# A change to a kernel

A Trainium2 kernel in raw Bass. Each change is traced through the code before it is run; then its result is given, and at the end why.

## The inputs

From the reference program:

~~~python
kernel_name = 'mk_sandwich_d2_jaxref_r8_45d5af'
~~~

The reference program's inputs, by name, type and shape:

~~~text
L0_attn_x: float32 [1, 2048, 256]
L0_attn_W_d_q: float32 [85, 256]
L0_attn_b_d_q: float32 [85]
L0_attn_q_norm_g: float32 [85]
L0_attn_q_norm_b: float32 [85]
L0_attn_W_u_q: float32 [256, 85]
L0_attn_b_u_q: float32 [256]
L0_attn_W_d_kv: float32 [136, 256]
L0_attn_b_d_kv: float32 [136]
L0_attn_kv_norm_g: float32 [128]
L0_attn_kv_norm_b: float32 [128]
L0_attn_W_u_kv: float32 [384, 128]
L0_attn_b_u_kv: float32 [384]
L0_attn_W_o: float32 [256, 256]
L0_attn_b_o: float32 [256]
L0_ffn_w_gate: int8 [256, 1024]
L0_ffn_w_up: int8 [256, 1024]
L0_ffn_w_down: int8 [1024, 256]
L0_ffn_s_gate: float32 [1024]
L0_ffn_s_up: float32 [1024]
L0_ffn_s_down: float32 [256]
L1_attn_w_qkv: float32 [768, 256]
L1_attn_b_qkv: float32 [768]
L1_attn_w_out: float32 [256, 256]
L1_attn_b_out: float32 [256]
L1_ffn_w_gate: int8 [256, 1024]
L1_ffn_w_up: int8 [256, 1024]
L1_ffn_w_down: int8 [1024, 256]
L1_ffn_s_gate: float32 [1024]
L1_ffn_s_up: float32 [1024]
L1_ffn_s_down: float32 [256]
~~~

## The kernel

This version passes the check below. Parts that the changes do not touch are left out, as marked.

~~~python
from contextlib import ExitStack
from collections import namedtuple
import numpy as np
import concourse.bass as bass
from concourse import mybir
ALU = mybir.AluOpType
ACT = mybir.ActivationFunctionType
AX = mybir.AxisListType
F32 = mybir.dt.float32
BF16 = mybir.dt.bfloat16
F16 = mybir.dt.float16
I8 = mybir.dt.int8
P = 128
T = 2048
C = 256
NT = T // P
KC = C // P
H = 16
DH = C // H
DQ = C // 3
DKV = C // 2
DN = DH // 2
DR = DH // 2
INTER = 1024
NI = INTER // P
EPS = 1e-5
CH = 512
NCH = T // CH
TPC = CH // P
HG = 4
NG = H // HG
Q_PARTS = (0, 0, 1, 1, 0, 2)
K_PARTS = (0, 1, 0, 1, 2, 0)
NSTACK = DH * len(Q_PARTS)
NM = 3
KROWS = NSTACK + NM
VW = DH + 1
MASKED = -3.0e38
SCALE = 1.0 / DH ** 0.5
COLS = {"q_g": 0, "q_b": 1, "kv_g": 2, "kv_b": 3, "b_uq": 4, "b_uq_swap": 6, "b_kn": 8, "b_kr": 9,
        "b_qk1": 10, "s_gate": (14, 30), "s_up": (22, 38),
        "cos": 46, "sin": 48}
NCOLS = 50
ROWS = {"b_down": (0, DQ + DKV), "b_v": ((213, 256), (725, 256)), "b_o": ((469, 256), (981, 256)),
        "s_down": ((1237, 256), (1493, 256)), "cos": (1749, 256), "sin": (2005, 256)}
NROWS = 2261
RING = 3
SLOTS = 3
PE_LAT, SEM_NS, DVE_NS, LOAD_NS = 130, 60, 66, 20000
LEAD = 50
Step = namedtuple("Step", "kind n g Q h r c kt off first last hp ring k j sel", defaults=(None,) * 14)
def plan_attention():
# ... lines 53 to 69 left out
    while yt < n_steps:
# ... lines 71 to 90 left out
        _, ready, kind = min(ready_now) if ready_now else min(cand, key=lambda x: (x[1], x[0]))
        pe = max(pe, ready)
        if kind == "S":
# ... lines 94 to 100 left out
            s_done += width // P
            last = si == len(s_units) or s_units[si][0] != n
            order.append(Step("S", n, g, Q, h=h, r=r, c=c, last=last, ring=ring))
            ring += 1
            if last:
# ... lines 106 to 108 left out
        elif kind == "MT":
# ... lines 110 to 112 left out
            ring_free[ring % RING] = dve + SEM_NS
            order.append(Step("MT", mt, g, Q, ring=ring))
            ring += 1
            m_rows[mt] = dve + 2800
            mt += 1
        elif kind == "YT":
# ... lines 119 to 121 left out
            ring_free[ring % RING] = dve + SEM_NS
            order.append(Step("YT", yt, g, Q, ring=ring))
            ring += 1
            yt += 1
        elif kind == "T":
# ... lines 127 to 133 left out
            pair_free[k % 2] = act + SEM_NS
            last = i == len(kts[n]) - 1 and hp == 1
            order.append(Step("T", n, g, Q, kt=kt, off=off, hp=hp, k=k, j=ti // 2, first=diag, last=last))
            k += 1
            if hp == 1:
# ... lines 139 to 146 left out
        else:
# ... lines 148 to 152 left out
            pe += 4 * (CH - off) / 2.4 * 1.08
            last = i == len(kts[n]) - 1
            order.append(Step("PV", n, g, Q, kt=kt, off=off, first=i == 0, last=last, j=pi,
                              sel=sel_used if diag else None))
            if last:
                act = max(act, pe + PE_LAT) + 480
# ... lines 159 to 161 left out
def build_program(nc, D, out):
    STEPS, ORDER = plan_attention()
    NSTEP = len(STEPS)
    RING_N = sum(1 for o in ORDER if o.ring is not None)
    T_N = sum(1 for o in ORDER if o.kind == "T")
    PV_N = sum(1 for o in ORDER if o.kind == "PV")
    SEL_N = max(o.sel for o in ORDER if o.kind == "PV" and o.sel is not None)
    MT_RING = {o.n: o.ring for o in ORDER if o.kind == "MT"}
    YT_RING = {o.n: o.ring for o in ORDER if o.kind == "YT"}
    LAST_T = {o.g: o.k for o in ORDER if o.kind == "T"}
    LAST_PV = {o.g: o.j for o in ORDER if o.kind == "PV"}
    with ExitStack() as ctx:
        def sb(name, shape, dt):
            return ctx.enter_context(nc.sbuf_tensor(name, shape, dt))
        def sem(name):
            return ctx.enter_context(nc.semaphore(name))
        X = sb("X", [P, NT, C], F32)
# ... lines 179 to 181 left out
        region_p = sb("region_p", [P, SLOTS * HG * CH], F32)
        q_stack = sb("q_stack", [P, 2, HG, T], BF16)
        k_stack = sb("k_stack", [P, 2, HG, T], BF16)
        w_attn = sb("w_attn", [P, 2048], F32)
        w_ffn = sb("w_ffn", [P, 3 * KC * INTER], BF16)
# ... lines 187 to 195 left out
        y_chunk = sb("y_chunk", [P, 2, CH], F32)
        m_tile = sb("m_tile", [P, 2, HG * TPC, NCH], F32)
        neg_max = sb("neg_max", [P, 2, HG * TPC], F32)
        m_rem = sb("m_rem", [P, 2, HG * TPC], F32)
# ... lines 200 to 207 left out
        ps = ctx.enter_context(nc.psum_tensor("ps", [P, 8, 512], F32))
        XT = region_a[:].rearrange("p (k t) -> p k t", k=KC)
        Y = region_a[:].rearrange("p (i c) -> p i c", i=NT)
        x16 = region_a[:].bitcast(F16).rearrange("p (s k t) -> p s k t", s=2, k=KC)
        V = region_v[:].rearrange("p (i c) -> p i c", i=NT)
        v_stage = region_vst[:].rearrange("p (b i h w) -> p b i h w", b=2, i=NT, h=HG)
        probs = region_p[:].rearrange("p (s h q) -> p s h q", s=SLOTS, h=HG)
        A = region_p[:, 0:NT * C].rearrange("p (i c) -> p i c", i=NT)
        c_down = region_p[:, 0:NT * (DQ + DKV)].rearrange("p (i c) -> p i c", i=NT)
        q_flat = q_stack[:].rearrange("p b h t -> p (b h t)").bitcast(F32)
        cq_t, ckv_t = (q_flat[:, i * T:(i + 1) * T] for i in (2, 3))
        y_t = q_flat[:, 0:2 * CH].rearrange("p (b k t) -> p b k t", b=2, k=KC * 2)
        gate_r = region_v[:, 0:2 * CH].rearrange("p (s t) -> p s t", s=2)
        fuse_r = region_v[:, 2 * CH:5 * CH].rearrange("p (s t) -> p s t", s=3)
        frem_r = region_v[:, 5 * CH:8 * CH].rearrange("p (s t) -> p s t", s=3)
        flo_r = region_vst[:, 0:3 * CH // 2].bitcast(BF16).rearrange("p (s t) -> p s t", s=3)
        fuse_hi = fuse_r.bitcast(BF16).rearrange("p s (t two) -> p s t two", two=2)[:, :, :, 1]
        frem_hi = frem_r.bitcast(BF16).rearrange("p s (t two) -> p s t two", two=2)[:, :, :, 1]
        w_down = w_attn[:, 0:KC * 213].rearrange("p (k c) -> p k c", k=KC)
        w_kr = w_attn[:, 426:426 + KC * DR].rearrange("p (k c) -> p k c", k=KC)
        w_uq = w_attn[0:DQ, 506:762]
        w_uq_swap = w_attn[0:DQ, 762:1018]
        w_kn = w_attn[:, 1018:1146]
        w_v0 = w_attn[:, 1146:1402]
        w_qkv = w_attn[:, 0:KC * 3 * C].rearrange("p (k c) -> p k c", k=KC)
        w_o = w_attn[:, 1536:2048].rearrange("p (k c) -> p k c", k=KC)
        w_gate, w_up = (w_ffn[:, i * KC * INTER:(i + 1) * KC * INTER].rearrange("p (k c) -> p k c", k=KC)
                        for i in range(2))
        w_dn = w_ffn[:, 2 * KC * INTER:].rearrange("p (k c) -> p k c", k=NI)
        psT = ps[:, 0:4, :].rearrange("p (b h) q -> p b h q", b=2)
        RING0, PV_BANK = 4, 7
        def col(name, width=1, n=P, layer=None, at=0):
            c = COLS[name] if layer is None else COLS[name][layer]
            return cols[0:n, c + at:c + at + width]
        def row(name, layer=None):
            a, n = ROWS[name] if layer is None else ROWS[name][layer]
            return rows[:, a:a + n]
        consts_in = sem("consts_in")
        x_in = [sem(f"x_in{i}") for i in range(4)]
        w_in = [sem(f"w_in{L}") for L in range(2)]
        wraw_in = [sem(f"wraw_in{L}") for L in range(2)]
        wffn_done = [sem(f"wffn_done{L}") for L in range(2)]
        setup_done = sem("setup_done")
        ones_done = sem("ones_done")
        out_stored = sem("out_stored")
        def Sems(stage, *names):
            return namedtuple(stage, names)(*[sem(f"{stage}_{n}") for n in names])
        TURN_IN = ("stats_done", "std_done", "rstd_done", "normed", "added")
        TURN_OUT = ("stats2", "var2", "std2", "rstd2", "xhat", "tpose", "moved_a", "moved_v")
        turn = [Sems(f"turn{k}", *(TURN_IN if k > 0 else ()), *(TURN_OUT if k < 4 else ())) for k in range(5)]
        SPLIT = ("u_ps", "val", "hi", "rem", "mid", "lo", "v_ps", "v_sb")
        proj = [Sems("proj0", *SPLIT, "rot", "down_ps", "down_sb", "stat", "var", "std", "rstd", "z", "zt_ps", "zq_sb",
                     "zkv_sb"), Sems("proj1", *SPLIT)]
        parts_stored = [[sem(f"parts_stored{L}{b}") for b in range(3)] for L in range(2)]
        stack_in = [[sem(f"stack{L}{b}") for b in range(2)] for L in range(2)]
        s = Sems("att", "ring_filled", "ring_free", "negmax", "mparts", "t_filled", "exp_done", "selected",
                 "pv_done", "y_evac", "rcp", "v_staged", "v_ones")
        mrows_in = [sem(f"mrows_in{i}") for i in range(2)]
        MROWS_N = 16 * HG * (NSTEP // 2)
        oproj = [Sems(f"oproj{L}", "yt_ps", "yt_sb", "o_ps", "o_sb", "st") for L in range(2)]
        ffn = [Sems(f"ffn{L}", "gu_ps", "gate", "fuse", "rem", "lo", "down", "evac", "st") for L in range(2)]
        UNITS = [
            [("kr", 0, c) for c in range(NCH)] + [("q", 0, c) for c in range(NCH)]
            + [("kn", 0, c) for c in range(NCH)] + [("q", 1, c) for c in range(NCH)],
            [("qk", m, c) for m in (0, 2, 1, 3) for c in range(NCH)],
        ]
        NU = 16
        VU = NT // 2
        EARLY = (12, 8)
        def v_after(L, u):
            if u < EARLY[L]:
                return range(0)
            n = VU // (NU - EARLY[L])
            return range((u - EARLY[L]) * n, (u - EARLY[L] + 1) * n)
        part_dram = {"q": D["q_parts"], "kn": D["kn_parts"], "kr": D["kr_parts"]}
        def unit_rows(L, u):
            kind, m, c = UNITS[L][u]
            return DR if kind == "kr" else P
        def unit_dram(L, u):
            kind, m, c = UNITS[L][u]
            if kind == "qk":
                t, m = (D["q_parts"], m) if m < 2 else (D["k_parts"], m - 2)
            else:
                t = part_dram[kind]
            n = unit_rows(L, u)
            return t[:, m * P:m * P + n, c * CH:(c + 1) * CH].rearrange("s r t -> r s t")
        block = ctx.enter_context(nc.Block())
        @block.sync
        def _(sp):
            xin = D["x"].rearrange("(i p) c -> p i c", p=P)
            for g in range(4):
                sp.dma_start(X[:, 4 * g:4 * g + 4, :], xin[:, 4 * g:4 * g + 4, :]).then_inc(x_in[g], 16)
            for L in range(2):
                def stack_dmas(g):
                    b = g % 2
                    hs = slice(g * HG * DH, (g + 1) * HG * DH)
                    dmas = []
                    for k, part in enumerate(Q_PARTS):
                        dmas.append((q_stack[DH * k:DH * (k + 1), b, :, :],
                                     D["q_parts"][part, hs, :].rearrange("(h d) t -> d h t", h=HG)))
                    for k, part in enumerate(K_PARTS):
                        if L == 0:
                            src = D["kn_parts"][part, g * HG * DN:(g + 1) * HG * DN, :]
                            dmas.append((k_stack[DH * k:DH * k + DN, b, :, :], src.rearrange("(h d) t -> d h t", h=HG)))
                            if g < 2:
                                dmas.append((k_stack[DH * k + DN:DH * (k + 1), b, :, :],
                                             D["kr_parts"][part, :, :].rearrange("d (o t) -> d o t", o=1)
                                             .broadcast_to([DR, HG, T])))
                        else:
                            dmas.append((k_stack[DH * k:DH * (k + 1), b, :, :],
                                         D["k_parts"][part, hs, :].rearrange("(h d) t -> d h t", h=HG)))
                    return dmas
                def load(b, dma):
                    sp.dma_start(dma[0], dma[1]).then_inc(stack_in[L][b], 16)
                stack0 = stack_dmas(0)
                for u in range(NU):
                    sp.wait_ge(proj[L].lo, u + 1)
                    n = unit_rows(L, u)
                    sp.dma_start(unit_dram(L, u), parts[0:n, u % 3, :, :]).then_inc(parts_stored[L][u % 3], 16)
                    if u == EARLY[L]:
                        for b in range(3):
                            sp.wait_ge(parts_stored[L][b], 16 * ((EARLY[L] - b + 2) // 3))
                    if u >= EARLY[L]:
                        for dma in stack0[:-(-len(stack_dmas(0)) // (NU - EARLY[L]))]:
                            load(0, dma)
                            stack0.remove(dma)
                if L == 0:
                    sp.wait_ge(proj[L].v_ps, VU)
                for dma in stack_dmas(1):
                    load(1, dma)
                for b in range(3):
                    sp.wait_ge(parts_stored[L][b], 16 * ((NU - b + 2) // 3))
                queue = []
                for o in ORDER:
                    if o.kind == "MT":
                        sp.wait_ge(s.ring_free, L * RING_N + o.ring + 1)
                        for h in range(HG):
                            dst = q_stack[NSTACK:KROWS, o.g % 2, h, o.Q * CH:(o.Q + 1) * CH].rearrange(
                                "m (r t) -> m r t", r=TPC)
                            src = m_rows[h * NM * TPC:(h + 1) * NM * TPC, o.n % 2, :]
                            sp.dma_start(dst, src).then_inc(mrows_in[o.n % 2], 16)
                    if o.kind == "T" and o.k == LAST_T[o.g] and o.g + 2 < NG:
                        sp.wait_ge(s.t_filled, L * T_N + o.k + 1)
                        queue = [(o.g % 2, dma) for dma in stack_dmas(o.g + 2)]
                    elif queue and o.kind == "T":
                        load(*queue.pop(0))
            for g in range(4):
                sp.wait_ge(turn[4].added, 4 * g + 4)
                sp.dma_start(out.rearrange("(i p) c -> p i c", p=P)[:, 4 * g:4 * g + 4, :],
                             X[:, 4 * g:4 * g + 4, :]).then_inc(out_stored, 16)
            sp.wait_ge(out_stored, 64)
        @block.gpsimd
        def _(pool):
            def load_weights(L):
                if L == 0:
                    pool.dma_start(w_down, D["w_down"]).then_inc(w_in[0], 16)
                    pool.dma_start(w_kr, D["w_kr"]).then_inc(w_in[0], 16)
                    pool.dma_start(w_uq, D["w_uq"]).then_inc(w_in[0], 16)
                    pool.dma_start(w_uq_swap, D["w_uq_swap"]).then_inc(w_in[0], 16)
                    pool.dma_start(w_kn, D["w_kn"]).then_inc(w_in[0], 16)
                    pool.dma_start(w_v0, D["w_v0"]).then_inc(w_in[0], 16)
                else:
                    pool.wait_ge(oproj[0].o_ps, NT // 2)
                    pool.dma_start(w_qkv, D["w_qkv"]).then_inc(w_in[1], 16)
                pool.dma_start(w_o, D["w_o"][L]).then_inc(w_in[L], 16)
            def load_ffn(L):
                if L == 1:
                    pool.wait_ge(wffn_done[0], 3)
                raw = w_raw[:].bitcast(mybir.dt.int32).rearrange("p (s c) -> p s c", s=3)
                for s, name in enumerate(("w_gate", "w_up", "w_dn")):
                    pool.dma_start(raw[:, s, :], D[name][L]).then_inc(wraw_in[L], 16)
            pool.dma_start(cols[:], D["cols"]).then_inc(consts_in, 16)
            pool.dma_start(rows[:], D["rows"].broadcast_to([P, NROWS])).then_inc(consts_in, 16)
            pool.dma_start(ident[:], D["ident"]).then_inc(consts_in, 16)
            pool.dma_start(ident_bf[:], D["ident_bf"]).then_inc(consts_in, 16)
            pool.dma_start(causal[:], D["causal"]).then_inc(consts_in, 16)
            load_weights(0)
            load_ffn(0)
            nc.gpsimd.memset(k_stack[NSTACK:KROWS, :, :, :], 1.0).then_inc(ones_done, 1)
            pool.wait_ge(ones_done, 1)
            def split_lo(L, u):
                n = unit_rows(L, u)
                pool.wait_ge(proj[L].mid, u + 1)
                nc.gpsimd.tensor_tensor(parts[0:n, u % 3, 2, :], rem[0:n, u % 2, :], parts[0:n, u % 3, 1, :],
                                        ALU.subtract).then_inc(proj[L].lo, 1)
            def add_residual(k, i):
                pool.wait_ge(turn[k].normed, i + 1)
                nc.gpsimd.tensor_tensor(X[:, i, :], X[:, i, :], A[:, i, :], ALU.add).then_inc(turn[k].added, 1)
            def stage_ones(L):
                nc.gpsimd.memset(v_stage[:, :, :, :, DH:VW], 1.0).then_inc(s.v_ones, 1)
            for L in range(2):
                if L == 0:
                    stage_ones(0)
                for u in range(NU):
                    split_lo(L, u)
                pool.wait_ge(proj[L].v_sb, VU)
                if L == 1:
                    stage_ones(1)
                def stage_values(g):
                    nc.gpsimd.tensor_copy(v_stage[:, g % 2, :, :, 0:DH],
                                          V[:, :, g * HG * DH:(g + 1) * HG * DH].rearrange("p i (h d) -> p i h d", h=HG)
                                          ).then_inc(s.v_staged, 1)
                stage_values(0)
                stage_values(1)
                for o in ORDER:
                    if o.kind == "S" and o.last:
                        nm, mr = (m[:, o.n % 2, :].rearrange("p (h r) -> p h r", h=HG) for m in (neg_max, m_rem))
                        mp = m_parts[:, o.n % 2, 0:NM * HG * TPC].rearrange("p (h s r) -> p s h r", s=NM, h=HG)
# ... lines 416 to 425 left out
                        nc.gpsimd.tensor_tensor(mp[:, 2, :, :], mr, mp[:, 1, :, :], ALU.subtract).then_inc(s.mparts, 1)
                    if o.kind == "T" and o.first and o.hp == 1:
                        pool.wait_ge(s.exp_done, L * T_N + o.k + 1)
                        blk = probs[:, o.j % SLOTS, :, o.off:o.off + P]
                        nc.gpsimd.affine_select(out=blk, in_=blk, compare_op=ALU.is_ge, fill=0.0, base=0,
                                                pattern=[[0, HG], [1, P]], channel_multiplier=-1
                                                ).then_inc(s.selected, 1)
                    if o.kind == "PV" and o.j == LAST_PV[o.g] and o.g + 2 < NG:
                        pool.wait_ge(s.pv_done, L * PV_N + o.j + 1)
                        stage_values(o.g + 2)
                if L == 0:
                    load_weights(1)
                for i in range(NT):
                    add_residual(1 + 2 * L, i)
                for u in range(NCH * NI):
                    pool.wait_ge(ffn[L].rem, u + 1)
                    if u >= 3:
# ... lines 443 to 450 left out
        def _(act):
            def turn_scalar(k):
# ... lines 453 to 460 left out
                for u in range(NT // 2):
                    act.wait_ge(tn.tpose, u + 1)
                    src = ps[:, u % 4, :].rearrange("p (k t) -> p k t", k=KC)
                    if k % 2 == 0:
                        nc.scalar.copy(XT[:, :, u * 2 * P:(u + 1) * 2 * P], src).then_inc(tn.moved_a, 1)
                    else:
                        nc.scalar.copy(x16[:, 0, :, u * 2 * P:(u + 1) * 2 * P], src).then_inc(tn.moved_a, 1)
            def convert_ffn(L):
                act.wait_ge(wraw_in[L], 48)
                if L == 1:
                    act.wait_ge(ffn[0].down, NCH * NI)
                n = KC * INTER
                for k in range(3):
                    nc.scalar.copy(w_ffn[:, k * n:(k + 1) * n], w_raw[:, k * n:(k + 1) * n]).then_inc(wffn_done[L], 1)
            def split_hi(L, u):
                n = unit_rows(L, u)
                act.wait_ge(proj[L].val, u + 1)
                if u >= 3:
                    act.wait_ge(parts_stored[L][u % 3], 16 * (u // 3))
                nc.scalar.copy(parts[0:n, u % 3, 0, :], val[0:n, u % 2, :]).then_inc(proj[L].hi, 1)
            def split_mid(L, u):
                n = unit_rows(L, u)
                act.wait_ge(proj[L].rem, u + 1)
                nc.scalar.copy(parts[0:n, u % 3, 1, :], rem[0:n, u % 2, :]).then_inc(proj[L].mid, 1)
            act.wait_ge(setup_done, 3)
            for L in range(2):
                turn_scalar(2 * L)
                convert_ffn(L)
                if L == 0:
                    p = proj[0]
                    act.wait_ge(p.stat, 2 * NT)
                    nc.scalar.activation(std[:], mv[:, :, :, 1], ACT.Sqrt, bias=eps[:]).then_inc(p.std, 1)
                    for g in range(NCH):
                        act.wait_ge(p.zt_ps, g + 1)
                        nc.scalar.activation(cq_t[0:DQ, g * CH:(g + 1) * CH], ps[0:DQ, 4 + 2 * (g % 2), :], ACT.Identity,
                                             scale=col("q_g", n=DQ), bias=col("q_b", n=DQ)).then_inc(p.zq_sb, 1)
                for u in range(NU):
                    split_hi(L, u)
                    if u > 0:
# ... lines 500 to 530 left out
        def _(dve):
            def stats_of(src, i, which, after, done):
                nc.vector.bn_stats(stats[:, i, which, :], src).then_inc(after, 1)
                dve.wait_ge(after, i + 1)
                nc.vector.bn_aggr(mv[:, i, which, :], stats[:, i, which, :]).then_inc(done, 1)
            def turn_vector(k):
                tn = turn[k]
# ... lines 538 to 564 left out
            def unit_value(L, u):
                p = proj[L]
                kind, m, c = UNITS[L][u]
                n = unit_rows(L, u)
                dve.wait_ge(p.u_ps, u + 1)
                if u >= 2:
                    dve.wait_ge(p.rem, u - 1)
                dst = val[0:n, u % 2, :]
                b = 2 * (u % 2)
                bias = {"kr": col("b_kr", n=n), "q": col("b_uq", at=m), "kn": col("b_kn"),
                        "qk": col("b_qk1", at=m)}[kind]
                nc.vector.tensor_scalar(dst, ps[0:n, b, :], bias, None, ALU.add).then_inc(p.val, 1)
            def unit_rem(L, u):
                p = proj[L]
                n = unit_rows(L, u)
                dve.wait_ge(p.hi, u + 1)
                if u >= 2:
                    dve.wait_ge(p.lo, u - 1)
                nc.vector.tensor_tensor(rem[0:n, u % 2, :], val[0:n, u % 2, :], parts[0:n, u % 3, 0, :],
                                        ALU.subtract).then_inc(p.rem, 1)
            def v_value(L, v):
                dve.wait_ge(proj[L].v_ps, v + 1)
                for t in range(2):
                    ins = nc.vector.tensor_tensor(V[:, 2 * v + t, :], ps[:, 6 + v % 2, t * C:(t + 1) * C],
                                                  row("b_v", L), ALU.add)
                ins.then_inc(proj[L].v_sb, 1)
# ... lines 591 to 594 left out
            for L in range(2):
# ... lines 596 to 608 left out
                if L == 0:
                    for i in range(NT):
# ... lines 611 to 615 left out
                        dve.wait_ge(p.down_sb, i + 1)
                        for w, cs in enumerate((slice(0, DQ), slice(DQ, DQ + DKV))):
                            nc.vector.bn_stats(stats[:, i, w, :], c_down[:, i, cs]).then_inc(p.var, 1)
                        dve.wait_ge(p.var, 2 * i + 2)
# ... lines 620 to 624 left out
                    for i in range(NT):
                        for w, cs in enumerate((slice(0, DQ), slice(DQ, DQ + DKV))):
                            nc.vector.tensor_scalar(c_down[:, i, cs], c_down[:, i, cs], mv[:, i, w, 0:1],
                                                    rstd[:, i, w:w + 1], ALU.subtract, ALU.mult).then_inc(p.z, 1)
                    for g in range(NCH):
                        dve.wait_ge(p.zt_ps, g + 1)
                        nc.vector.tensor_scalar(ckv_t[:, g * CH:(g + 1) * CH], ps[:, 5 + 2 * (g % 2), :], col("kv_g"),
                                                col("kv_b"), ALU.mult, ALU.add).then_inc(p.zkv_sb, 1)
                for u in range(NU):
                    unit_value(L, u)
                    if u > 0:
                        unit_rem(L, u - 1)
                    for v in v_after(L, u):
                        v_value(L, v)
                unit_rem(L, NU - 1)
                base = L * RING_N
                for o in ORDER:
                    if o.kind == "S":
                        n = CH if o.c < o.Q else P * (o.r + 1)
                        if o.h == o.r == o.c == 0 and o.n >= 2:
                            dve.wait_ge(s.negmax, L * NSTEP + o.n - 1)
                        dve.wait_ge(s.ring_filled, base + o.ring + 1)
# ... lines 647 to 654 left out
                    if o.kind == "MT":
                        dve.wait_ge(s.ring_filled, base + o.ring + 1)
                        if o.n >= 2:
                            dve.wait_ge(mrows_in[o.n % 2], L * MROWS_N + 16 * HG * (o.n // 2))
                        src = ps[0:NM * HG * TPC, RING0 + o.ring % RING, 0:P // 2].bitcast(BF16)
                        nc.vector.tensor_copy(m_rows[:, o.n % 2, :], src).then_inc(s.ring_free, 1)
                    if o.kind == "YT":
                        dve.wait_ge(s.ring_filled, base + o.ring + 1)
                        y4 = ps[:, RING0 + o.ring % RING, :].rearrange("p (r h w) -> p r h w", r=TPC, h=HG)
                        if o.n >= 1:
                            dve.wait_ge(s.ring_free, base + YT_RING[o.n - 1] + 1)
                        nc.vector.reciprocal(recip[:], y4[:, :, :, DH]).then_inc(s.rcp, 1)
                        dve.wait_ge(s.rcp, L * NSTEP + o.n + 1)
                        dst = Y[:, TPC * o.Q:TPC * (o.Q + 1), o.g * HG * DH:(o.g + 1) * HG * DH]
                        nc.vector.tensor_tensor(dst.rearrange("p r (h d) -> p r h d", h=HG), y4[:, :, :, 0:DH],
                                                recip[:].rearrange("p r (h o) -> p r h o", o=1)
                                                .broadcast_to([P, TPC, HG, DH]), ALU.mult).then_inc(s.ring_free, 1)
                q = oproj[L]
                for u in range(NT // 2):
# ... lines 674 to 682 left out
                def down_out(c):
                    dve.wait_ge(f.down, NI * (c + 1))
                    for t in range(TPC):
                        i = TPC * c + t
                        nc.vector.tensor_tensor(A[:, i, :], ps[:, 4 + t, 0:C], row("s_down", L),
                                                ALU.mult).then_inc(f.evac, 1)
                    for t in range(TPC):
                        i = TPC * c + t
                        dve.wait_ge(f.evac, i + 1)
                        stats_of(A[:, i, :], i, 0, f.st, turn[2 + 2 * L].stats_done)
                for u in range(NCH * NI):
                    c, i = divmod(u, NI)
                    dve.wait_ge(f.gate, u + 1)
# ... lines 696 to 700 left out
                    nc.vector.tensor_tensor(frem_r[:, u % 3, :], fuse_r[:, u % 3, :], fuse_hi[:, u % 3, :],
                                            ALU.subtract).then_inc(f.rem, 1)
                    if i == 2 and c > 0:
                        down_out(c - 1)
                down_out(NCH - 1)
            turn_vector(4)
        @block.tensor
        def _(pe):
            def turn_tensor(k):
                tn = turn[k]
                for u in range(NT // 2):
# ... lines 712 to 722 left out
                    ins.then_inc(tn.tpose, 1)
            def mm(o, a, b, first, last):
                return pe.matmul(o, a, b, start=first, stop=last)
            def unit_products(L, u):
                p = proj[L]
                kind, m, c = UNITS[L][u]
                b = 2 * (u % 2)
                cs = slice(c * CH, (c + 1) * CH)
                if u >= 2:
                    pe.wait_ge(p.val, u - 1)
                if kind == "kr":
                    for kc in range(KC):
                        ins = mm(ps[0:DR, b, :], w_kr[:, kc, :], XT[:, kc, cs], kc == 0, kc == KC - 1)
                elif kind == "q":
                    pe.wait_ge(p.zq_sb, c + 1)
                    pe.wait_ge(p.rot, 6)
                    ins = mm(ps[:, b, :], w_uq[:, m * P:(m + 1) * P], cq_t[0:DQ, cs], True, True)
                elif kind == "kn":
                    pe.wait_ge(p.zkv_sb, c + 1)
                    ins = mm(ps[:, b, :], w_kn, ckv_t[:, cs], True, True)
                else:
                    for kc in range(KC):
                        ins = mm(ps[:, b, :], w_qkv[:, kc, m * P:(m + 1) * P], XT[:, kc, cs], kc == 0, kc == KC - 1)
                ins.then_inc(p.u_ps, 1)
            def v_products(L, v):
                p = proj[L]
                if L == 0 and v == 0:
                    pe.wait_ge(p.zkv_sb, NCH)
                if v >= 2:
                    pe.wait_ge(p.v_sb, v - 1)
                for t in range(2):
                    ts = slice((2 * v + t) * P, (2 * v + t + 1) * P)
                    o = ps[:, 6 + v % 2, t * C:(t + 1) * C]
                    if L == 0:
                        if v < 2:
                            pe.wait_ge(p.zq_sb, NCH)
                        ins = mm(o, ckv_t[:, ts], w_v0, True, True)
                    else:
                        for kc in range(KC):
                            ins = mm(o, XT[:, kc, ts], w_qkv[:, kc, 2 * C:3 * C], kc == 0, kc == KC - 1)
                ins.then_inc(p.v_ps, 1)
            pe.wait_ge(consts_in, 80)
            pe.wait_ge(setup_done, 3)
            pe.wait_ge(ones_done, 1)
            for L in range(2):
                p = proj[L]
                turn_tensor(2 * L)
                pe.wait_ge(turn[2 * L].moved_a, NT // 2)
                pe.wait_ge(w_in[L], 16 * (7 if L == 0 else 2))
                if L == 0:
                    for i in range(NT):
                        if i >= 2:
                            pe.wait_ge(p.down_sb, i - 1)
                        for kc in range(KC):
                            ins = mm(ps[:, 4 + i % 2, 0:DQ + DKV], XT[:, kc, i * P:(i + 1) * P], w_down[:, kc, :],
                                     kc == 0, kc == KC - 1)
                        ins.then_inc(p.down_ps, 1)
                    unit_products(0, 0)
                    unit_products(0, 1)
                    pe.wait_ge(p.down_sb, NT)
                    for g in range(NCH):
                        if g >= 2:
                            pe.wait_ge(p.zq_sb, g - 1)
                            pe.wait_ge(p.zkv_sb, g - 1)
                        b = 4 + 2 * (g % 2)
                        for t in range(TPC):
                            i = TPC * g + t
                            pe.wait_ge(p.z, 2 * i + 2)
                            pe.transpose(ps[0:DQ, b, t * P:(t + 1) * P], c_down[:, i, 0:DQ], ident[:])
                            ins = pe.transpose(ps[:, b + 1, t * P:(t + 1) * P], c_down[:, i, DQ:DQ + DKV], ident[:])
                        ins.then_inc(p.zt_ps, 1)
                    first = 2
                else:
                    first = 0
                for u in range(first, NU):
                    unit_products(L, u)
                    for v in v_after(L, u):
                        v_products(L, v)
                pe.wait_ge(p.val, NU)
                pe.wait_ge(p.v_sb, VU)
                seen = set()
                stepped = set()
                for o in ORDER:
                    if o.ring is not None and o.ring >= RING:
                        pe.wait_ge(s.ring_free, L * RING_N + o.ring - RING + 1)
                    if o.kind == "S":
                        if o.g not in seen:
                            seen.add(o.g)
                            n_dma = [len(Q_PARTS) + len(K_PARTS) * (2 if L == 0 and g < 2 else 1) for g in (o.g % 2, o.g)]
                            pe.wait_ge(stack_in[L][o.g % 2], 16 * (n_dma[0] if o.g < 2 else sum(n_dma)))
                        n = CH if o.c < o.Q else P * (o.r + 1)
                        bank = ps[:, RING0 + o.ring % RING, :]
                        ins = mm(bank[:, 0:n], q_stack[0:NSTACK, o.g % 2, o.h, o.Q * CH + o.r * P:o.Q * CH + (o.r + 1) * P],
                                 k_stack[0:NSTACK, o.g % 2, o.h, o.c * CH:o.c * CH + n], True, o.c < o.Q)
                        if o.c == o.Q:
                            ins = mm(bank[:, n - P:n], ident_bf[:], causal[:], False, True)
                        ins.then_inc(s.ring_filled, 1)
                    if o.kind == "MT":
                        pe.wait_ge(s.mparts, 4 * (L * NSTEP + o.n + 1))
                        pe.transpose(ps[:, RING0 + o.ring % RING, 0:P // 2].bitcast(BF16),
                                     m_parts[:, o.n % 2, :], ident_bf[:]).then_inc(s.ring_filled, 1)
                    if o.kind == "T":
                        if o.n not in stepped:
                            stepped.add(o.n)
                            pe.wait_ge(mrows_in[o.n % 2], L * MROWS_N + 16 * HG * (o.n // 2 + 1))
                        if o.k >= 2:
                            pe.wait_ge(s.exp_done, L * T_N + o.k - 1)
                        for h in range(2):
                            hh = 2 * o.hp + h
                            ins = mm(psT[:, o.k % 2, h, o.off:CH],
                                     k_stack[0:KROWS, o.g % 2, hh, o.kt * P:(o.kt + 1) * P],
                                     q_stack[0:KROWS, o.g % 2, hh, o.Q * CH + o.off:(o.Q + 1) * CH], True, True)
                        ins.then_inc(s.t_filled, 1)
                    if o.kind == "PV":
                        if o.sel is not None:
                            pe.wait_ge(s.selected, L * SEL_N + o.sel)
                        else:
                            pe.wait_ge(s.exp_done, L * T_N + 2 * o.j + 2)
                        if o.first:
                            pe.wait_ge(s.v_staged, L * NG + o.g + 1)
                            if o.n == 0:
                                pe.wait_ge(s.v_ones, L + 1)
                            if o.n > 0:
                                pe.wait_ge(s.y_evac, L * NSTEP + o.n)
                        for h in range(HG):
                            ins = mm(ps[32 * h:32 * h + VW, PV_BANK, o.off:CH], v_stage[:, o.g % 2, o.kt, h, :],
                                     probs[:, o.j % SLOTS, h, o.off:CH], o.first, o.last)
                        ins.then_inc(s.pv_done, 1)
                    if o.kind == "YT":
# ... lines 852 to 859 left out
                def o_transpose(u):
                    if u >= 2:
                        pe.wait_ge(q.yt_sb, u - 1)
                    for t in range(2):
                        for kc in range(KC):
                            ins = pe.transpose(ps[:, u % 2, (2 * t + kc) * P:(2 * t + kc + 1) * P],
                                               Y[:, 2 * u + t, kc * P:(kc + 1) * P], ident[:])
                    ins.then_inc(q.yt_ps, 1)
# ... lines 868 to 883 left out
                def down(u):
                    c, i = divmod(u, NI)
                    pe.wait_ge(f.lo, u + 1)
                    if i == 0 and c > 0:
                        pe.wait_ge(f.evac, TPC * c)
                    for t in range(TPC):
                        for k, part in enumerate((fuse_hi, frem_hi, flo_r)):
                            ins = mm(ps[:, 4 + t, 0:C], part[:, u % 3, t * P:(t + 1) * P], w_dn[:, i, :],
                                     i == 0 and k == 0, i == NI - 1 and k == 2)
                    ins.then_inc(f.down, 1)
                for u in range(NCH * NI):
                    c, i = divmod(u, NI)
                    if u >= 2:
                        pe.wait_ge(f.fuse, u - 1)
                    for w, bank in ((w_gate, u % 2), (w_up, 2 + u % 2)):
                        for kc in range(KC):
                            for k in range(2):
                                ins = mm(ps[:, bank, :], w[:, kc, i * P:(i + 1) * P],
                                         x16[:, k, kc, c * CH:(c + 1) * CH], kc == 0 and k == 0,
                                         kc == KC - 1 and k == 1)
                    ins.then_inc(f.gu_ps, 1)
                    if u >= 2:
                        down(u - 2)
                down(NCH * NI - 2)
                down(NCH * NI - 1)
def kernel(**inputs):
    import concourse.bacc as bacc
    from concourse.bass_utils import run_bass_kernel_spmd
    w = {k: np.asarray(v) for k, v in inputs.items()}
    swap = np.arange(C).reshape(H, DH).copy()
    swap[:, DN:] = np.roll(swap[:, DN:], DR // 2, axis=1)
    swap = swap.reshape(-1)
    inv_freq = (np.float32(1.0 / 10000.0) ** (np.arange(0, DR, 2, dtype=np.float32) / np.float32(DR))).astype(np.float32)
    freqs = np.arange(H, dtype=np.float32)[:, None] * inv_freq[None, :]
    cos, sin = np.cos(freqs).astype(np.float32), np.sin(freqs).astype(np.float32)
    cos_row = np.concatenate([np.ones((H, DN), np.float32), cos, cos], axis=1).reshape(-1)
    sin_row = np.concatenate([np.zeros((H, DN), np.float32), sin, -sin], axis=1).reshape(-1)
    def tiles(a):
        return np.ascontiguousarray(a.reshape(-1, P, a.shape[1]).transpose(1, 0, 2))
    u_kv = w["L0_attn_W_u_kv"].reshape(H, DN + DH, DKV)
    b_ukv = w["L0_attn_b_u_kv"].reshape(H, DN + DH)
    cols = np.zeros((P, NCOLS), np.float32)
    cols[:DQ, 0], cols[:DQ, 1] = w["L0_attn_q_norm_g"], w["L0_attn_q_norm_b"]
    cols[:, 2], cols[:, 3] = w["L0_attn_kv_norm_g"], w["L0_attn_kv_norm_b"]
    cols[:, 4:6] = w["L0_attn_b_u_q"].reshape(2, P).T
    cols[:, 6:8] = w["L0_attn_b_u_q"][swap].reshape(2, P).T
    cols[:, 8] = b_ukv[:, :DN].reshape(-1)
    cols[0:DR, 9] = w["L0_attn_b_d_kv"][DKV:]
    cols[:, 46:48], cols[:, 48:50] = cos_row.reshape(2, P).T, sin_row.reshape(2, P).T
    cols[:, 10:14] = w["L1_attn_b_qkv"][:2 * C].reshape(4, P).T
    for L in range(2):
        cols[:, COLS["s_gate"][L]:COLS["s_gate"][L] + NI] = w[f"L{L}_ffn_s_gate"].reshape(NI, P).T
        cols[:, COLS["s_up"][L]:COLS["s_up"][L] + NI] = w[f"L{L}_ffn_s_up"].reshape(NI, P).T
    rows = np.concatenate([w["L0_attn_b_d_q"], w["L0_attn_b_d_kv"][:DKV], b_ukv[:, DN:].reshape(-1), w["L0_attn_b_o"],
                           w["L1_attn_b_qkv"][2 * C:], w["L1_attn_b_out"], w["L0_ffn_s_down"],
                           w["L1_ffn_s_down"], cos_row, sin_row]).reshape(1, NROWS)
    bf = mybir.dt.np(BF16)
    arrays = {
# ... lines 942 to 948 left out
        "w_uq_swap": np.ascontiguousarray(w["L0_attn_W_u_q"][swap].T),
        "w_kn": np.ascontiguousarray(u_kv[:, :DN].reshape(H * DN, DKV).T),
        "w_v0": np.ascontiguousarray(u_kv[:, DN:].reshape(H * DH, DKV).T),
        "w_qkv": tiles(w["L1_attn_w_qkv"].T),
        "w_o": np.stack([tiles(w["L0_attn_W_o"].T), tiles(w["L1_attn_w_out"].T)]),
# ... lines 954 to 957 left out
    D = {k: nc.dram_tensor(f"in_{k}", v.shape, mybir.dt.from_np(v.dtype), kind="ExternalInput").ap()
         for k, v in arrays.items()}
    for name, n in (("q_parts", C), ("k_parts", C), ("kn_parts", H * DN), ("kr_parts", DR)):
        D[name] = nc.dram_tensor(name, (3, n, T), BF16, kind="Internal").ap()
    out = nc.dram_tensor("out_dram", (T, C), F32, kind="ExternalOutput").ap()
# ... lines 963 to 966 left out
~~~

## The check

Each version is built for the chip and then run in the instruction-level simulator with its race detector on. The run must end, and the outputs must be finite and agree with the reference within bounds. A version can fail by a data race, a semaphore race, a deadlock, NaN or inf, wrong values, a read of memory that it has not written, or a refusal by the build. The simulator fills memory that was never written with NaN and refuses most reads of bytes that still belong to an earlier tile.

## Change 1, to the kernel above

~~~diff
--- before.py
+++ after.py
@@ -260,6 +260,7 @@
                      "zkv_sb"), Sems("proj1", *SPLIT)]
         parts_stored = [[sem(f"parts_stored{L}{b}") for b in range(3)] for L in range(2)]
         stack_in = [[sem(f"stack{L}{b}") for b in range(2)] for L in range(2)]
+        stack_half = [sem(f"stack_half{L}") for L in range(2)]
         s = Sems("att", "ring_filled", "ring_free", "negmax", "mparts", "t_filled", "exp_done", "selected",
                  "pv_done", "y_evac", "rcp", "v_staged", "v_ones")
         mrows_in = [sem(f"mrows_in{i}") for i in range(2)]
@@ -267,9 +268,8 @@
         oproj = [Sems(f"oproj{L}", "yt_ps", "yt_sb", "o_ps", "o_sb", "st") for L in range(2)]
         ffn = [Sems(f"ffn{L}", "gu_ps", "gate", "fuse", "rem", "lo", "down", "evac", "st") for L in range(2)]
         UNITS = [
-            [("kr", 0, c) for c in range(NCH)] + [("q", 0, c) for c in range(NCH)]
-            + [("kn", 0, c) for c in range(NCH)] + [("q", 1, c) for c in range(NCH)],
-            [("qk", m, c) for m in (0, 2, 1, 3) for c in range(NCH)],
+            [(kind, 0, c) for c in range(NCH) for kind in ("kr", "q", "kn")] + [("q", 1, c) for c in range(NCH)],
+            [("qk", m, c) for c in range(NCH) for m in (0, 2)] + [("qk", m, c) for c in range(NCH) for m in (1, 3)],
         ]
         NU = 16
         VU = NT // 2
@@ -298,39 +298,46 @@
             for g in range(4):
                 sp.dma_start(X[:, 4 * g:4 * g + 4, :], xin[:, 4 * g:4 * g + 4, :]).then_inc(x_in[g], 16)
             for L in range(2):
-                def stack_dmas(g):
+                def stack_dmas(g, ts=slice(0, T)):
                     b = g % 2
                     hs = slice(g * HG * DH, (g + 1) * HG * DH)
                     dmas = []
                     for k, part in enumerate(Q_PARTS):
-                        dmas.append((q_stack[DH * k:DH * (k + 1), b, :, :],
-                                     D["q_parts"][part, hs, :].rearrange("(h d) t -> d h t", h=HG)))
+                        dmas.append((q_stack[DH * k:DH * (k + 1), b, :, ts],
+                                     D["q_parts"][part, hs, ts].rearrange("(h d) t -> d h t", h=HG)))
                     for k, part in enumerate(K_PARTS):
                         if L == 0:
-                            src = D["kn_parts"][part, g * HG * DN:(g + 1) * HG * DN, :]
-                            dmas.append((k_stack[DH * k:DH * k + DN, b, :, :], src.rearrange("(h d) t -> d h t", h=HG)))
+                            src = D["kn_parts"][part, g * HG * DN:(g + 1) * HG * DN, ts]
+                            dmas.append((k_stack[DH * k:DH * k + DN, b, :, ts], src.rearrange("(h d) t -> d h t", h=HG)))
                             if g < 2:
-                                dmas.append((k_stack[DH * k + DN:DH * (k + 1), b, :, :],
-                                             D["kr_parts"][part, :, :].rearrange("d (o t) -> d o t", o=1)
-                                             .broadcast_to([DR, HG, T])))
+                                dmas.append((k_stack[DH * k + DN:DH * (k + 1), b, :, ts],
+                                             D["kr_parts"][part, :, ts].rearrange("d (o t) -> d o t", o=1)
+                                             .broadcast_to([DR, HG, ts.stop - ts.start])))
                         else:
-                            dmas.append((k_stack[DH * k:DH * (k + 1), b, :, :],
-                                         D["k_parts"][part, hs, :].rearrange("(h d) t -> d h t", h=HG)))
+                            dmas.append((k_stack[DH * k:DH * (k + 1), b, :, ts],
+                                         D["k_parts"][part, hs, ts].rearrange("(h d) t -> d h t", h=HG)))
                     return dmas
-                def load(b, dma):
-                    sp.dma_start(dma[0], dma[1]).then_inc(stack_in[L][b], 16)
-                stack0 = stack_dmas(0)
+                def load(b, dma, done=None):
+                    sp.dma_start(dma[0], dma[1]).then_inc(done or stack_in[L][b], 16)
+                stored = [0, 0, 0]
+                ready = []
                 for u in range(NU):
                     sp.wait_ge(proj[L].lo, u + 1)
                     n = unit_rows(L, u)
                     sp.dma_start(unit_dram(L, u), parts[0:n, u % 3, :, :]).then_inc(parts_stored[L][u % 3], 16)
-                    if u == EARLY[L]:
+                    stored[u % 3] += 16
+                    if u + 1 in (EARLY[L] // 2 + 1, EARLY[L] + 1):
                         for b in range(3):
-                            sp.wait_ge(parts_stored[L][b], 16 * ((EARLY[L] - b + 2) // 3))
-                    if u >= EARLY[L]:
-                        for dma in stack0[:-(-len(stack_dmas(0)) // (NU - EARLY[L]))]:
-                            load(0, dma)
-                            stack0.remove(dma)
+                            sp.wait_ge(parts_stored[L][b], stored[b] - (16 if b == u % 3 else 0))
+                        half = 0 if u < EARLY[L] else 1
+                        dmas = stack_dmas(0, slice(half * T // 2, (half + 1) * T // 2))
+                        ready += [(dma, half) for dma in dmas]
+                        pace = -(-len(ready) // (EARLY[L] // 2 if half == 0 else NU - EARLY[L]))
+                    for dma, half in ready[:pace] if ready else []:
+                        load(0, dma, stack_half[L] if half == 0 else None)
+                    del ready[:pace if ready else 0]
+                for dma, half in ready:
+                    load(0, dma, stack_half[L] if half == 0 else None)
                 if L == 0:
                     sp.wait_ge(proj[L].v_ps, VU)
                 for dma in stack_dmas(1):
@@ -801,12 +808,14 @@
                 pe.wait_ge(p.val, NU)
                 pe.wait_ge(p.v_sb, VU)
                 seen = set()
+                n_half = 16 * (len(Q_PARTS) + len(K_PARTS) * (2 if L == 0 else 1))
+                pe.wait_ge(stack_half[L], n_half)
                 stepped = set()
                 for o in ORDER:
                     if o.ring is not None and o.ring >= RING:
                         pe.wait_ge(s.ring_free, L * RING_N + o.ring - RING + 1)
                     if o.kind == "S":
-                        if o.g not in seen:
+                        if o.g not in seen and (o.g > 0 or o.Q >= NCH // 2):
                             seen.add(o.g)
                             n_dma = [len(Q_PARTS) + len(K_PARTS) * (2 if L == 0 and g < 2 else 1) for g in (o.g % 2, o.g)]
                             pe.wait_ge(stack_in[L][o.g % 2], 16 * (n_dma[0] if o.g < 2 else sum(n_dma)))
~~~

### Trace

1. The diff, hunk by hunk.
- Hunk 1 adds `stack_half`, two semaphores, one per layer.
- Hunk 2 reorders `UNITS`. Layer 0 becomes `kr,q,kn` for each chunk `c`, then four `("q", 1, c)`. Layer 1 becomes m = 0,2 for each chunk, then m = 1,3 for each chunk.
- Hunk 3 (sync queue) gives `stack_dmas` a time slice `ts`, splits the group 0 stack load into two halves of T, paces them through `ready`/`pace`, and counts stores in `stored`. It touches `q_stack`, `k_stack` buffer 0, `parts_stored`, `stack_half` and `stack_in[L][0]`.
- Hunk 4 (tensor queue) adds a wait on `stack_half[L]` and delays the `stack_in` wait of group 0 until `o.Q >= NCH // 2`.

2. `stack_half`: are increments and waits equal in number? Layer 0 has 6 Q parts and 6 K parts with two DMAs each, so 18 DMAs give 288. The wait value is `16 * (6 + 6 * 2)` = 288. Layer 1 has 12 DMAs, giving 192, and the wait is 192. Each layer has its own semaphore and waits for the full total, so partial increments of single DMAs cannot meet it early. Closed.

3. Layer 0 trips of the new store loop, EARLY = 12. The trigger fires at u+1 = 7 and 13, so u = 6 and u = 12. At u = 6 `stored` is [48, 32, 32] and the waits are 32, 32, 32, which should mean stores 0..5. Those are kr, q, kn for c = 0 and 1, i.e. columns 0..1023, the slice `slice(0, 1024)`. Group 0 takes Q rows 0..63 and kn rows 0..31, both inside m = 0.
The question is whether the in-flight store of unit 6, on the same semaphore, can fill the wait for 32 while store 3 is unfinished. `split_hi` for u = 6 waits `parts_stored[0] >= 16 * 2` before store 6 can exist, and store 6 follows `proj[L].lo` >= 7, which follows that wait. So store 3 has landed already. At u = 12 the same argument uses `16 * 4` on slot 0. Closed by `act.wait_ge(parts_stored[L][u % 3], 16 * (u // 3))`.

4. Layer 1, EARLY = 8: triggers at u = 4 and u = 8. At u = 4 `stored` is [32, 32, 16], waits 32, 16, 16, meaning stores 0..3, which are m = 0, 2 for c = 0, 1. At u = 8 `stored` is [48, 48, 48], waits 48, 48, 32, meaning stores 0..7. The halves match the chunks. The in-flight stores sit on slot 1 and slot 2, and `split_hi` for u = 4 and u = 8 waited for 16 and 32 there. Closed.

5. Pacing. Layer 0: 18 entries, pace = ceil(18/6) = 3, u = 6..11 issues all 18. At u = 12, 18 more, pace = ceil(18/4) = 5, issuing 5, 5, 5, 3. Layer 1: 12 entries at pace 3 over u = 4..7, then pace 2 over u = 8..13. Before the first trigger `pace` is unbound, but `ready[:pace] if ready else []` tests `ready` first, and so does the `del` line. No name error. Half 1 puts 288 or 192 on `stack_in[L][0]`, so `16 * n_dma[0]` still fits, and for g = 2 the sum is 18 + 12 = 30 DMAs, as issued. Closed.

6. Buffer reuse by the earlier loads. `cq_t` and `ckv_t` are `q_flat` parts 2 and 3; `q_flat` has 2*4*2048/2 = 8192 fp32 columns, so they start at 4096, which is buffer 1 of `q_stack`. The half loads write buffer 0 only. `y_t` lies in buffer 0, but its reads belong to the output projection of layer 0, ahead of layer 1 units on the tensor queue, and the loads wait on `lo` of unit 4. No overlap in printed lines.

7. Tensor reads of a half stack. With Q < 2, an S matmul reads Q columns below 1024 and keys with `o.c <= o.Q`, so below 1024. The first group 0 S with Q >= 2 waits for half 1, and T steps for that Q depend on row maxima made from its S steps. The body of `plan_attention` is partly left out, but the wait sits at the first such S in any order. Nothing found here.

8. The reordered units on the tensor queue. Every consumer indexes `UNITS` by u, so any fixed index with an assumption about its kind matters. Layer 0 has:
`unit_products(0, 0)`
`unit_products(0, 1)`
issued after the down products and before the loop `for g in range(NCH)` that does the transposes of `c_down`. Formerly both were `kr` units, which need only `w_kr` and `XT`. Now unit 0 is `("kr", 0, 0)` and unit 1 is `("q", 0, 0)`, since `kind` is the inner loop of the comprehension.
For u = 1 the `u >= 2` wait is skipped and the branch `elif kind == "q":` executes `pe.wait_ge(p.zq_sb, c + 1)`, with c = 0, so `zq_sb >= 1`.

9. Who raises `zq_sb`? The scalar queue, in `act.wait_ge(p.zt_ps, g + 1)` followed by the `Identity` activation with `.then_inc(p.zq_sb, 1)`. For g = 0 it needs `zt_ps >= 1`. Who raises `zt_ps`? Only `ins.then_inc(p.zt_ps, 1)` at the end of the tensor queue's transpose loop, which stands after `unit_products(0, 1)`. The tensor queue is stopped at its wait and cannot reach those transposes.
Could the TensorE reorder window help? The Trainium skill's TensorE page lets only LDWEIGHTS be pulled ahead; matmuls stay in program order, and a transpose is a matmul. The wait is never passed.

10. Can the missing lines break the cycle? The left-out scalar and vector lines stand in other phases, and the printed `zq_sb` increment stands directly under its `zt_ps` wait; the tensor block between the down products and the transposes is printed whole. The vector queue cannot help either: its `zkv_sb` work also waits for `zt_ps >= 1`. The cycle is PE waits `zq_sb` 1, ACT waits `zt_ps` 1, PE must issue the transposes. It does not depend on data or timing.

11. Other places. The later prologue `first = 2` then starts with `("kn", 0, 0)`, which waits on `zkv_sb`; after the transposes that would be satisfiable. Layer 1 uses `first = 0` and `qk` units, which need no `z` result. Bank use of `ps` by `b = 2 * (u % 2)` is unchanged.

12. Weighing. The half-load counts, store waits and stack reads hold; the risk is in the unit order. The forecast is a hang in the layer 0 projection on every schedule: the tensor queue stops at `pe.wait_ge(p.zq_sb, c + 1)` for unit 1 before it has issued the transposes that lead to that increment. No half load is reached before this, since sync needs `lo` of unit 6, so no race or wrong value comes first.

Verdict before the run: it deadlocks (chance of passing: 2 in 100).

### Result

The version deadlocked.

~~~text
DeadlockException: Deadlock detected!
simulate(): machine quiescent with 33 timeline(s) still parked — deadlock:
  core 0 I-1438: parked on SemWait { wait: SyncWait { sync_type: semaphore, id: 182, ant_name: Some("proj0_zt_ps"), wait_mode: sem_ge_imm, wait_value: Some(1), wait_reg: None }, receive_overhead_ns: 8 }
  core 0 I-4161: parked on SemWait { wait: SyncWait { sync_type: semaphore, id: 182, ant_name: Some("proj0_zt_ps"), wait_mode: sem_ge_imm, wait_value: Some(1), wait_reg: None }, receive_overhead_ns: 7 }
[cut]
~~~

## Trying a fix

Steps 8 to 10 found this fault. Both printed rows wait for `proj0_zt_ps` (semaphore 182) to reach 1, the increment their cycle withholds; the message is cut before the tensor queue's row. Only unit 1 must move behind the transposes; unit 0 is still `kr`.

~~~diff
--- before.py
+++ after.py
@@ -786,5 +786,4 @@
                         ins.then_inc(p.down_ps, 1)
                     unit_products(0, 0)
-                    unit_products(0, 1)
                     pe.wait_ge(p.down_sb, NT)
                     for g in range(NCH):
@@ -799,5 +798,5 @@
                             ins = pe.transpose(ps[:, b + 1, t * P:(t + 1) * P], c_down[:, i, DQ:DQ + DKV], ident[:])
                         ins.then_inc(p.zt_ps, 1)
-                    first = 2
+                    first = 1
                 else:
                     first = 0
~~~

The transposes now precede unit 1, so `zt_ps` can release `zq_sb` and `zkv_sb`. Starting at 1 still issues 16 units in order, keeping every `u_ps` count; unit 1 keeps bank 2, apart from transpose banks 4 to 7. The vector queue reads units only after its `zkv_sb` loop. The `rot` wait is met if its increments likely precede the unit loops. The half loads, never reached before, are the remaining risk; their counts recount correctly. Chance of passing: 88 in 100.

The patched version passed the check.

The run confirms that the cycle is gone and that nothing else in the check fails; it was in the simulator, not on a chip. The patch cures the fault and keeps the new order and both half loads. It gives up issuing unit 1 ahead of the transposes, which its `zq_sb` wait forbids there. The forecast's word on `rot` guessed at left-out lines; the run shows that the wait is met, not where its increments stand.

## Why change 1 failed

The rule is in the code: an engine's queue stops at its wait, so the increment that the wait needs must not depend on work later in that same queue.

Before change 1 the early call `unit_products(0, 1)` was safe because unit 1 was `("kr", 0, 1)`, which takes no `zq_sb` wait. A chip would hang too (not run): the Trainium skill's page on debugging hangs names unsatisfiable semaphore waits as a cause.

The trace in hindsight. Steps 8 and 9 decided it, by expanding `UNITS` to unit 1 and following `zq_sb` back to `zt_ps`.

Step 10 is false in "The left-out scalar and vector lines stand in other phases". The vector gaps around the `down_sb` wait and before the `p.z` loop lie inside this same layer 0 projection. The cycle stands anyway, on the printed `zq_sb` increment and the tensor block printed whole.

The other counts recompute: waits of 32, 32, 32 at u = 6, totals of 288 and 192, and 30 DMAs for group 2 in layer 0. Step 6 rests on left-out lines for the readers of `y_t`, and step 7 partly on the left-out plan. The deadlock settles nothing about the half loads; the patched version keeps them and ran clean in the simulator.

To carry over. When a table of work units is reordered, expand the new order and check each call with a fixed unit index: the waits that the new kind brings must not depend, directly or through other queues, on work that stands later on the same queue.
